# A change to a kernel

A Trainium2 kernel in raw Bass. Each change is traced through the code before it is run; then its result is given, and at the end why.

## The inputs

The reference program's inputs, by name, type and shape:

~~~text
x: float32 [4, 128, 512]
ctx_512: float32 [4, 2048, 256]
L0_xattn_Wq: float32 [512, 512]
L0_xattn_bq: float32 [512]
L0_xattn_Wk: float32 [256, 512]
L0_xattn_bk: float32 [512]
L0_xattn_Wv: float32 [256, 512]
L0_xattn_bv: float32 [512]
L0_attn_D: float32 [512]
L0_attn_Lambda_re: float32 [64]
L0_attn_Lambda_im: float32 [64]
L0_attn_log_dt: float32 [512]
L0_attn_W_re: float32 [512, 64]
L0_attn_W_im: float32 [512, 64]
L0_ffn_w_gate: float32 [512, 8]
L0_ffn_b_gate: float32 [8]
L0_ffn_W1: float32 [8, 512, 2048]
L0_ffn_b1: float32 [8, 2048]
L0_ffn_W2: float32 [8, 2048, 512]
L0_ffn_b2: float32 [8, 512]
~~~

## The kernel

This version passes the check below. Parts that the changes do not touch are left out, as marked.

~~~python
from contextlib import ExitStack
import concourse.bass as bass
from concourse import mybir
F32 = mybir.dt.float32
F32R = mybir.dt.float32r
I32 = mybir.dt.int32
U32 = mybir.dt.uint32
ALU = mybir.AluOpType
ACT = mybir.ActivationFunctionType
AX = mybir.AxisListType.X
P = 128
NB, LQ, D = 4, 128, 512
LK, DC = 2048, 256
NS = 64
NE, DM = 8, 2048
DCH, CCH, MCH = D // P, DC // P, DM // P
KCH = LK // P
NQ = 4
# ... lines 19 to 34 stand in the diff
TABLES = {}
_at = 0
for _name, _n in (("ident", P), ("ones", P), ("cos_f", P), ("sin_f", P), ("cos_t", P), ("sin_t", P),
                  ("pick", P + BL - 1), ("own", HG), ("token", NB), ("earlier", P), ("iota", P), ("blocks", NB), ("rank_e", NE),
                  ("before_e", (NE + 1) * NE)):
# ... lines 40 to 46 stand in the diff
T0, T1, T2, O_BANK = 4, 5, 6, 7
H_BANK, T_BANK, Y_BANK = (4, 5), (6, 7), 0
FILLS = [(S_BANK[d], ("wqk", d)) for d in range(DCH)]
FILLS += [((T0, T1, T2, O_BANK)[b], ("xnT", b)) for b in range(NB)] + [(S_BANK[3], ("bias",))]
# ... lines 51 to 72 left out
def perceiver_layer(nc, x, ctx, ctx_turned, wq_t, wkb_t, bkq, wv, bv, log_dt, w_ri, lam, d_skip,
                    w_gate, b_gate, w1, b1, w2, b2, times, tables, out):
    sorted_rows = nc.dram_tensor("sorted_rows", ((NB + 1) * P, D + 2), F32, kind="Internal").ap()
    with ExitStack() as stack:
        def sb(name, shape, dt=F32):
            return stack.enter_context(nc.sbuf_tensor(name, shape, dt))
        def sem(name):
            return stack.enter_context(nc.semaphore(name))
        bank = stack.enter_context(nc.psum_tensor("bank", [P, 8, 512], F32))
# ... lines 82 to 91 stand in the diff
        hbuf = sb("hbuf", [P, 1024])
        late = sb("late", [P, 5 * D])
        kfreq = late[:, 0:2 * D].rearrange("p (k h) -> p k h", k=2)
        wri = late[:, 2 * D:4 * D].rearrange("p (k h) -> p k h", k=2)
        dt_sb = late[:, 4 * D:5 * D]
        xs_t = late[:].rearrange("p (c n) -> p c n", c=DCH)
        small_at = next_at()
        small = sb("small", [P, 1024])
        tab = sb("tab", [P, TABLE_COLS])
# ... lines 101 to 105 left out
        ident, ones = table("ident"), table("ones")
# ... lines 107 to 131 left out
        def steps_of(first, last):
            return slice(HG * first, HG * last)
        wk_at = 4 * D - DCH * WK
        wk_sb = late[:, wk_at:4 * D].rearrange("p (e c) -> p e c", e=DCH)
        spectra = [[half[:, i * D:(i + 1) * D] for i in range(4)] for half in (work[:, 2048:4096], probs)]
        xn2_t = wri[:, 1, :].rearrange("p (c n) -> p c n", c=DCH)
        wv_sb = hbuf[:].rearrange("p (c n) -> p c n", c=CCH)
        round_v = small[:].rearrange("p (a h) -> p a h", h=D)
        by_group = small[:].rearrange("p (g n) -> p g n", n=2 * HG)
# ... lines 141 to 158 stand in the diff
        _next = [0]
        def col(n):
            _next[0] += n
            assert _next[0] <= COLS
            return cols[:, _next[0] - n:_next[0]]
        lam_c, decay, times_c = col(2), col(1), col(AH + BL + 3)
        step_l, phase_c = times_c[:, 0:AH + BL], times_c[:, AH + BL:]
        step_mag, step_ph = col(AH + BL), step_l
        bn6, mv = col(6), col(2 * NB)
        rstd, var_eps, m_half = col(NB), col(NB), col(NB)
        bkq_sb = col(2 * DCH).rearrange("p (e k) -> p e k", k=2)
        bkq_prod, bkq_sum = col(DCH), col(1)
        qbias, wqb, q_bk = col(3), col(DCH), col(NB)
        row_stats, nbias = col(2 * NB * NQ), col(NB)
        qmax, rsum = row_stats[:, 0:NB * NQ], row_stats[:, NB * NQ:]
# ... lines 174 to 179 stand in the diff
            return tab[:, rt0 + i:rt0 + i + n]
        lmax = route(0, 4)
        lsub = route(4, 32).rearrange("p (b e) -> p b e", e=NE)
# ... lines 183 to 187 left out
        prob = x_ext[:, :, D:D + 1].rearrange("p b o -> p (b o)")
# ... lines 189 to 191 left out
        nwin = tab[:, rt1 + 32:rt1 + 40]
# ... lines 193 to 201 left out
        win_i = icols[:, 0:NE + 1]
        off_i = icols[:, 9:17]
# ... lines 204 to 207 left out
        filled = [sem(f"bank{k}_filled") for k in range(8)]
        drained = [sem(f"bank{k}_drained") for k in range(8)]
        place_loaded = [sem(f"place{k}_loaded") for k in range(NSLOT)]
# ... lines 211 to 218 left out
        b2_loaded = [sem(f"b2_{i}_loaded") for i in range(NB2)]
# ... lines 220 to 232 left out
        xn1_ready, bkq_ready, rmax_ready = sem("xn1_ready"), sem("bkq_ready"), sem("rmax_ready")
        u_ready, xn2_ready = sem("u_ready"), sem("xn2_ready")
        xn2_hi_ready, xn2_lo_ready = sem("xn2_hi_ready"), sem("xn2_lo_ready")
# ... lines 236 to 254 stand in the diff
            b, n = FILL_NO[what]
            eng.wait_ge(filled[b], n)
        def after_read(eng, what):
            b, n = FILL_NO[what]
            eng.wait_ge(drained[b], n)
        def may_fill(eng, what):
            b, n = FILL_NO[what]
            if n > 1:
                eng.wait_ge(drained[b], n - 1)
            return bank[:, b, :]
        def did_fill(ins, what):
            ins.then_inc(filled[FILL_NO[what][0]], 1)
        def may_read(eng, what):
            after_fill(eng, what)
            return bank[:, FILL_NO[what][0], :]
        def did_read(ins, what):
            ins.then_inc(drained[FILL_NO[what][0]], 1)
        def sorted_tokens(eng, c, copy):
# ... lines 273 to 307 stand in the diff
            sp.dma_start(dt_sb, log_dt.partition_broadcast(P)).then_inc(params_loaded, 16)
            sp.dma_start(wk_sb, wkb_t.rearrange("(e p) c -> p e c", p=P)).then_inc(qk_loaded, 16)
            def load_wq(d):
                sp.dma_start(wq_sb[:, :, d * P:(d + 1) * P],
                             wq_t[:, d * P:(d + 1) * P].rearrange("(e p) c -> p e c", p=P)).then_inc(wq_loaded[d], 16)
            def load_x(b):
                sp.dma_start(x_sb[:, b, :], x[b * P:(b + 1) * P, :]).then_inc(x_loaded[b], 16)
# ... lines 315 to 322 left out
            sp.dma_start(tab[:], tables).then_inc(tab_loaded, 16)
            def load_turned(b):
                sp.dma_start(ctx_t[b], ctx_turned[b].rearrange("(c p) n -> p c n", p=P)) \
                    .then_inc(place_loaded[2 * (b % 2)], 16)
            def load_context(b):
                sp.dma_start(ring[:, 2 * (b % 2) + 1, :], ctx[b].rearrange("(p k) c -> p (k c)", p=P)) \
                    .then_inc(place_loaded[2 * (b % 2) + 1], 16)
            load_turned(0)
            load_context(0)
            sp.dma_start(wv_sb, wv.rearrange("(c p) n -> p c n", p=P)).then_inc(wv_loaded, 16)
# ... lines 333 to 335 left out
            sp.dma_start(wri, w_ri.rearrange("k n h -> n k h")).then_inc(wri_loaded, 16)
            sp.dma_start(d_sb, d_skip).then_inc(d_loaded, 16)
            after_fill(sp, ("s", 0, NQ - 1))
            load_turned(2)
            after_fill(sp, ("s", 1, NQ - 1))
            load_turned(3)
            after_fill(sp, ("pv", 0))
            load_context(2)
            after_fill(sp, ("pv", 1))
# ... lines 345 to 351 stand in the diff
                else:
                    src = w2[e].rearrange("(m p) n -> p m n", p=P)[:, (u - 2) * 8:(u - 1) * 8, :]
                    dst = place.rearrange("p (m n) -> p m n", m=8)
# ... lines 355 to 382 stand in the diff
            act.dma_start(lam_c, lam).then_inc(params_loaded, 16)
            act.dma_start(times_c, times).then_inc(params_loaded, 16)
            act.dma_start(bkq_sb, bkq.rearrange("(e p) k -> p e k", p=P)).then_inc(bkq_loaded, 16)
            act.dma_start(wg_sb[:], w_gate.rearrange("(c p) e -> p c e", p=P)).then_inc(gate_loaded, 16)
            act.dma_start(bg_sb[:], b_gate.partition_broadcast(P)).then_inc(gate_loaded, 16)
# ... lines 388 to 401 left out
            def a_sines(i):
                act.wait_ge(a_phase_ready, 2 * i + 2)
                sines = a_tab[:, :, steps_of(max(4 * i, 1), 4 * i + 4)]
                act.activation(sines, sines, ACT.Sin, scale=-TWO_PI).then_inc(a_sin_ready, 1)
            def b_sines(i):
                act.wait_ge(b_turned_ready, 2 * i + 2)
                sines = b_sin1[:, max(4 * i, 1):4 * i + 4, :]
                act.activation(sines, sines, ACT.Sin, scale=-TWO_PI).then_inc(b_sin_ready, 1)
                act.wait_ge(half_ready, 2)
                sines = b_sin2[:, max(4 * i, 1):4 * i + 4, :]
                act.activation(sines, sines, ACT.Sin, scale=-TWO_PI, bias=quarter).then_inc(b_sin_ready, 1)
# ... lines 413 to 436 left out
            def softmax_exp(b, j):
# ... lines 438 to 442 left out
                did_read(act.activation(probs[:, j * 512:(j + 1) * 512], src, ACT.Exp,
                                        bias=nbias[:, b:b + 1], accum_out=rsum[:, NQ * b + j:NQ * b + j + 1]),
# ... lines 445 to 450 left out
            def a_magnitudes(first, last):
                act.wait_ge(step_mag_ready, 1)
                for step in range(first, last):
# ... lines 454 to 457 left out
                    ins = act.activation(a_mags[i][:, :, steps_of(k, k + 1)], heads(dt_sb), ACT.Exp,
                                         scale=step_mag[:, step:step + 1])
# ... lines 460 to 524 left out
            act.activation(pick_r[:], table("pick"), ACT.Identity).then_inc(pick_ready, 1)
# ... lines 526 to 534 left out
            def rows_high(b):
                act.wait_ge(xn2_ready, b + 1)
                act.activation(xn2_hi[b], xn2[:, b, :], ACT.Identity).then_inc(xn2_hi_ready, 1)
# ... lines 538 to 540 left out
            after_fill(act, ("k3", 1))
            act.dma_start(b1_sb, b1).then_inc(bias_loaded, 16)
            act.wait_ge(lsub_ready, 1)
            act.activation(lexp, lsub, ACT.Exp).then_inc(lexp_ready, 1)
            act.wait_ge(windows_ready, 2)
            bounds = [act.value_load(win_i[0:1, e:e + 1], min_val=0, max_val=MAXW) for e in range(2)]
# ... lines 547 to 616 stand in the diff
            def link(ins):
                steps[0] += 1
                ins.then_inc(dve_step, 1)
                dve.wait_ge(dve_step, steps[0])
            dve.memset(m_half, -0.5).then_inc(half_ready, 1)
            dve.memset(quarter, TWO_PI / 4).then_inc(half_ready, 1)
            dve.wait_ge(dt_ready, 2)
            dve.tensor_scalar(step_mag, step_l, decay, -1.0, ALU.mult, ALU.mult).then_inc(step_mag_ready, 1)
            dve.tensor_scalar(step_ph, step_l, lam_c[:, 1:2], 1.0 / TWO_PI, ALU.mult, ALU.mult) \
                .then_inc(step_ph_ready, 1)
            def phases(turns, whole, n, ready):
# ... lines 628 to 631 left out
                dve.tensor_tensor(turns, whole, turns, ALU.subtract).then_inc(ready, 1)
            def a_phases(i):
                first, last = max(2 * i, 1), 2 * i + 2
                phases(a_tab[:, :, steps_of(first, last)], by_group[:, :, steps_of(0, last - first)], i + 1, a_phase_ready)
            def b_phases(i):
                first, last = max(2 * i, 1), 2 * i + 2
                phases(b_sin1[:, first:last, :], round_v[:, 0:last - first, :], AH // 2 + i + 1, b_phase_ready)
            def b_turned(i):
                dve.wait_ge(b_phase_ready, i + 1)
                dve.wait_ge(rows_sent, 32)
                here = b_sin1[:, max(2 * i, 1):2 * i + 2, :]
                dve.scalar_tensor_tensor(out=b_sin2[:, max(2 * i, 1):2 * i + 2, :], in0=here, scalar=-0.25, in1=here,
                                         op0=ALU.is_lt, op1=ALU.add).then_inc(b_turned_ready, 1)
# ... lines 645 to 669 left out
            dve.tensor_reduce(bkq_sum, bkq_prod, AX, ALU.add).then_inc(bkq_ready, 1)
# ... lines 671 to 691 left out
            def row_bias(b):
                link(dve.tensor_reduce(rmax, qmax[:, NQ * b:NQ * b + NQ], AX, ALU.max))
                link(dve.tensor_tensor(rmax_q, rmax, q_bk[:, b:b + 1], ALU.add))
                dve.tensor_tensor(nbias[:, b:b + 1], q_bk[:, b:b + 1], rmax_q, ALU.subtract).then_inc(rmax_ready, 1)
            def a_table(i):
# ... lines 697 to 699 left out
                rows = a_tab[:, :, steps_of(4 * i + first, 4 * i + 4)]
                dve.tensor_tensor(rows, rows, a_mags[i][:, :, steps_of(first, 4)], ALU.mult).then_inc(a_mags_used, 1)
# ... lines 702 to 709 left out
            def b_sum(i):
                rows = fine(i)
                return dve.tensor_tensor(b_sin1[:, rows, :], b_sin1[:, rows, :], b_sin2[:, rows, :], ALU.add)
            def b_table(i):
                rows = fine(i)
# ... lines 715 to 724 left out
                did_read(dve.tensor_tensor(dst, src[:, :, :, two, :], own, ALU.mult), ("k1", f))
# ... lines 726 to 735 left out
                did_read(dve.tensor_copy(k_time, src), ("k2",))
# ... lines 737 to 871 left out
            def rows_low(b):
                dve.wait_ge(xn2_hi_ready, b + 1)
                dve.wait_ge(xn2_ready, b + 1)
                dve.tensor_tensor(xn2_lo[b], xn2[:, b, :], xn2_hi[b], ALU.subtract).then_inc(xn2_lo_ready, 1)
# ... lines 876 to 893 left out
            dve.tensor_tensor(lsub, logits, per_e(lmax), ALU.subtract).then_inc(lsub_ready, 1)
# ... lines 895 to 898 left out
            for b in range(NB):
                link(dve.tensor_tensor(seq_before[:, b + 1, :], seq_before[:, b, :], seq_counts[:, b, :], ALU.add))
            counts = seq_before[:, NB, :]
            did_read(dve.tensor_tensor(slot_e, seq_before[:, 0:NB, :], ranks, ALU.add), ("route",))
# ... lines 903 to 909 stand in the diff
            link(dve.tensor_reduce(slot, slot_e, AX, ALU.add))
            link(dve.tensor_tensor(slot_k, slot.unsqueeze(2).to_broadcast([P, NB, NB]),
                                   table("blocks").unsqueeze(1).to_broadcast([P, NB, NB]), ALU.subtract))
            for b in range(NB):
                dve.tensor_tensor(onehot[:, b, :].rearrange("p (k s) -> p k s", k=NB),
                                  table("iota").unsqueeze(1).to_broadcast([P, NB, P]),
                                  slot_k[:, b, :].unsqueeze(2).to_broadcast([P, NB, P]), ALU.is_equal) \
                    .then_inc(onehot_ready, 1)
            link(dve.tensor_scalar(nwin, nwin, ROUND, None, ALU.add))
            link(dve.tensor_scalar(nwin, nwin, ROUND, None, ALU.subtract))
            link(dve.tensor_tensor(cum_prod, before, nwin.unsqueeze(1).to_broadcast([P, NE + 1, NE]), ALU.mult))
            link(dve.tensor_reduce(cum9, cum_prod, AX, ALU.add))
            dve.tensor_copy(win_i, cum9).then_inc(windows_ready, 1)
# ... lines 923 to 992 stand in the diff
                tiles = slice(0, NB) if k == 1 else slice((k - 2) % NB, (k - 2) % NB + 1)
                pool.wait_ge(var_ready, k)
                pool.tensor_tensor(rstd[:, tiles], var_eps[:, tiles], m_half[:, tiles], ALU.pow) \
# ... lines 996 to 999 left out
            for i in range(2):
                rows = slice(i * P // 2, (i + 1) * P // 2)
                pool.dma_start(sorted_rows[NB * P:, :][rows], pad_rows[rows]).then_inc(rows_sent, 16)
# ... lines 1003 to 1007 left out
            for b in range(NB):
                pool.wait_ge(xn1_ready, b + 1)
                pool.dma_start(x_sb[:, b, :], bv.partition_broadcast(P), accum_op=ALU.add).then_inc(bias_added_to[b], 16)
            for k in range(1, 2 * NB + 1):
                inverse_root(k + 1)
            pool.wait_ge(rows_ready, 2)
            pool.wait_ge(prob_ready, 1)
            for b in range(NB):
                pool.indirect_dma_start(sorted_rows, bass.IndirectOffsetOnAxis(ap=row_i[:, b:b + 1], axis=0),
# ... lines 1017 to 1041 stand in the diff
                return slice(c * P, (c + 1) * P)
            def keep_warm(n, row):
                for _ in range(n):
                    pe.matmul(bank[:, O_BANK, 0:row.shape[1]], row[:, 0:P], row, start=True, stop=True)
# ... lines 1046 to 1085 left out
            def scores(b, j):
                dst = may_fill(pe, ("s", b, j))
                if j == 0:
                    pe.wait_ge(place_loaded[2 * (b % 2)], 16 * (b // 2 + 1))
# ... lines 1090 to 1101 left out
            def probs_context(b, quarters=range(NQ)):
                for j in quarters:
                    if j == 0:
                        may_fill(pe, ("pv", b))
                        pe.wait_ge(place_loaded[2 * (b % 2) + 1], 16 * (b // 2 + 1))
# ... lines 1107 to 1119 left out
            def kernel_in_time():
# ... lines 1121 to 1124 left out
                pe.wait_ge(k_hi_ready, K1 // 2)
                for half in (k_hi, k_lo):
                    if half is k_lo:
                        pe.wait_ge(k_lo_ready, K1 // 2)
# ... lines 1129 to 1234 left out
            def sorting(c, batches):
                for b in batches:
                    dst = may_fill(pe, ("xs", c)) if b == 0 else bank[:, S_BANK[c], :]
                    pe.wait_ge(onehot_ready, b + 1)
                    pe.wait_ge(xn2_lo_ready, b + 1)
                    pe.matmul(dst, xn2_hi[b][:, col_slice(c)], onehot[:, b, :], start=b == 0, stop=False)
                    ins = pe.matmul(dst, xn2_lo[b][:, col_slice(c)], onehot[:, b, :], start=False, stop=b == NB - 1)
                if b == NB - 1:
                    did_fill(ins, ("xs", c))
# ... lines 1244 to 1287 stand in the diff
                pe.wait_ge(drained[b], FILL_COUNT[b])
# ... lines 1289 to 1307 stand in the diff
    def put(name, value):
        lo, hi = TABLES[name]
# ... lines 1310 to 1312 left out
    put("ident", np.eye(P))
# ... lines 1314 to 1370 left out
~~~

## The check

Each version is built for the chip and then run in the instruction-level simulator with its race detector on. The run must end, and the outputs must be finite and agree with the reference within bounds. A version can fail by a data race, a semaphore race, a deadlock, NaN or inf, wrong values, a read of memory that it has not written, or a refusal by the build. The simulator fills memory that was never written with NaN and refuses most reads of bytes that still belong to an earlier tile.

## Change 1, to the kernel above

~~~diff
--- before.py
+++ after.py
@@ -19,16 +19,15 @@
 KPQ = KCH // NQ
 AH, BL = 16, 8
 HG = P // AH
-MAXW = NE + (NB * LQ - NE) // P
-HB_CH = 4
+CT = 4
+TW = P // CT
+MAXW = NE + (NB * LQ - NE) // TW
 NB2 = 2
-NSLOT = 8
-NSPLIT = 4
-BLOCKS = (("h", 0), ("h", 1), ("h", 2), ("o", 0), ("h", 3), ("o", 1), ("o", 2), ("o", 3))
-PARTS = 2 * len(BLOCKS)
-WHOLE = (6, 14, 15)
-HALVED = PARTS - len(WHOLE)
+RING = 10
+NSLOT = RING + 1
 UNITS = 4
+HN = 1024 // CT
+HC = HN // P
 EPS = 1e-5
 ROUND = 1.5 * 2.0 ** 23
 TWO_PI = 6.283185307179586
@@ -40,7 +39,7 @@
     TABLES[_name] = (_at, _at + _n)
     _at += _n
 TABLE_COLS = _at
-COLS = 148
+COLS = 152
 K1 = 16
 WK = DC + 4
 S_BANK = [0, 1, 2, 3]
@@ -82,10 +81,12 @@
         def next_at():
             return -(-nc.sbuf_base // 32) * 32
         ring_at = next_at()
-        ring = sb("ring", [P, NSLOT + 2, 4096])
+        ring = sb("ring", [P, RING, 4096])
         x_ext = sb("x_ext", [P, NB, D + 2])
         x_sb = x_ext[:, :, 0:D]
-        x_rows_w = x_ext[:, 0, :]
+        x_rows_w = x_ext[0:TW, 0, :]
+        y_part = [x_ext[0:TW, k, 0:D] for k in (1, 2)]
+        y_sum = x_ext[0:TW, 3, 0:D]
         work_at = next_at()
         work = sb("work", [P, 4096])
         hbuf_at = next_at()
@@ -141,18 +142,16 @@
         pad_rows = work[:, 0:D + 2]
         k_time = small[:, 0:D]
         b1_sb = small[:, 0:NE * MCH].rearrange("p (e c) -> p e c", e=NE)
-        y_out = small[:, 512:1024]
-        b2_sb = [work[:, i * D:(i + 1) * D] for i in range(NB2)]
-        hid = [work[:, 2048 + i * D:2560 + i * D] for i in range(2)]
-        w_hi = nc.alloc_sbuf_tensor_at("w_hi", [P, NSPLIT, 2, 512], F32R, offset=ring_at + NSLOT * 16384)
-        w_lo = nc.alloc_sbuf_tensor_at("w_lo", [P, NSPLIT, 2, 512], F32R, offset=ring_at + (NSLOT + 1) * 16384)
-        x_hi = nc.alloc_sbuf_tensor_at("x_hi", [P, DCH, P], F32R, offset=work_at + 3072 * 4)
-        x_lo = nc.alloc_sbuf_tensor_at("x_lo", [P, DCH, P], F32R, offset=work_at + 3584 * 4)
+        xw = small[:, NE * MCH:NE * MCH + DCH * TW].rearrange("p (c n) -> p c n", c=DCH)
+        y_out = small[0:TW, 512:1024]
+        b2_sb = [tab[0:TW, P + i * D:P + (i + 1) * D] for i in range(NB2)]
+        hid = [hbuf[:, i * HN:(i + 1) * HN] for i in range(2)]
+        h_t = [hbuf[:, (2 + i) * HN:(3 + i) * HN].rearrange("p (c j n) -> p c j n", c=HC, j=CT) for i in range(2)]
+        w_hi = nc.alloc_sbuf_tensor_at("w_hi", [P, 4, 2, 512], F32R, offset=ring_at + 8 * 16384)
+        w_lo = nc.alloc_sbuf_tensor_at("w_lo", [P, 4, 2, 512], F32R, offset=ring_at + 9 * 16384)
         k_hi = w_hi[:].rearrange("p a b n -> p (a b) n")
         k_lo = nc.alloc_sbuf_tensor_at("k_lo", [P, BL, D], F32R, offset=ring_at + 6 * 16384)
         pick_r = nc.alloc_sbuf_tensor_at("pick_r", [P, P + BL - 1], F32R, offset=small_at + 512 * 4)
-        h_hi = nc.alloc_sbuf_tensor_at("h_hi", [P, 2, HB_CH, P], F32R, offset=hbuf_at)
-        h_lo = nc.alloc_sbuf_tensor_at("h_lo", [P, 2, HB_CH, P], F32R, offset=work_at + 1024 * 4)
         xn2_hi = [w_hi[:, 2 + b // 2, b % 2, :] for b in range(NB)]
         xn2_lo = [w_lo[:, 2 + b // 2, b % 2, :] for b in range(NB)]
         onehot = nc.alloc_sbuf_tensor_at("onehot", [P, NB, D], F32R, offset=work_at)
@@ -174,6 +173,8 @@
         rmax, rmax_q, rtot = col(1), col(1), col(1)
         quarter = col(1)
         spare = row_stats
+        row_cols = col(3)[0:TW]
+        row_prob, row_token, out_token = row_cols[:, 0:1], row_cols[:, 1:2].bitcast(U32), row_cols[:, 2:3].bitcast(U32)
         logits = tab[:, TABLES["pick"][0]:TABLES["pick"][0] + NB * NE].rearrange("p (b e) -> p b e", e=NE)
         rt0 = TABLES["cos_f"][0]
         def route(i, n):
@@ -236,19 +237,20 @@
         hot_ready, lsub_ready, lexp_ready = sem("hot_ready"), sem("lsub_ready"), sem("lexp_ready")
         windows_ready, rows_ready = sem("windows_ready"), sem("rows_ready")
         onehot_ready, pad_ready = sem("onehot_ready"), sem("pad_ready")
-        x_hi_ready, xw_ready = sem("x_hi_ready"), sem("xw_ready")
-        parts_used = sem("parts_used")
-        hi_ready, lo_ready = sem("hi_ready"), sem("lo_ready")
-        h_copied = [sem(f"h{p}_copied") for p in range(2)]
-        t_filled = [sem(f"t{p}_filled") for p in range(2)]
-        h_relu = [sem(f"h{p}_relu") for p in range(2)]
-        h_hi_ready = [sem(f"h{p}_hi_ready") for p in range(2)]
-        h_lo_ready = [sem(f"h{p}_lo_ready") for p in range(2)]
-        y_copied, y_added, rows_sent = sem("y_copied"), sem("y_added"), sem("rows_sent")
+        xw_ready = sem("xw_ready")
+        stages_done = sem("stages_done")
+        h_copied = [sem(f"h{s}_copied") for s in range(2)]
+        t_filled = [sem(f"t{s}_filled") for s in range(2)]
+        h_biased = [sem(f"h{s}_biased") for s in range(2)]
+        h_relu = [sem(f"h{s}_relu") for s in range(2)]
+        y_moved, y_part_ready, y_summed = sem("y_moved"), sem("y_part_ready"), sem("y_summed")
+        y_ready, rows_sent = sem("y_ready"), sem("rows_sent")
         sorted_sent, prob_ready = sem("sorted_sent"), sem("prob_ready")
-        x_rows_loaded, x_rows_ready = sem("x_rows_loaded"), sem("x_rows_ready")
+        x_rows_loaded, x_rows_used = sem("x_rows_loaded"), sem("x_rows_used")
         def weight_place(j):
-            return (0, 2, 1, 3, 4, 5, 7, 6)[j % NSLOT]
+            return (0, 2, 1, 3, 4, 5, 7, 6, 8, 9, 10)[j % NSLOT]
+        def weight_room(j):
+            return ring[:, weight_place(j), :] if weight_place(j) < RING else work[:]
         def weight_count(j):
             return j // NSLOT + (3 if weight_place(j) < NB else 1)
         def after_fill(eng, what):
@@ -273,35 +275,12 @@
             src = may_read(eng, ("xs", c))
             did_read(copy(xs_t[:, c, 0:NB * P], src), ("xs", c))
         def window_row(offset, i):
-            return nc.s_assert_within(offset + i * P, 0, NB * P,
+            return nc.s_assert_within(offset + i * TW, 0, NB * P,
                                       skip_runtime_bounds_check_because="windows cover only the tokens there are")
-        def unit_of(e, n):
-            what, i = BLOCKS[n // 2]
-            return UNITS * e + (0 if what == "h" else 2) + i // 2
-        def weight_part(e, n):
-            what, i = BLOCKS[n // 2]
-            g = n % 2
-            half = ring[:, weight_place(unit_of(e, n)), :]
-            if what == "h":
-                half = half.rearrange("p (d m) -> p d m", d=DCH)
-                return half[:, 2 * g:2 * g + 2, (i % 2) * 512:(i % 2 + 1) * 512]
-            m = HB_CH * (i % 2) + 2 * g
-            return half.rearrange("p (m n) -> p m n", m=8)[:, m:m + 2, :]
-        def wait_block(eng, w, what, i):
-            back = i < 0
-            n = 2 * BLOCKS.index((what, i % 4)) + 2
-            eng.wait_ge(parts_used, PARTS * w + n + (0 if back else PARTS))
-        def halved(n):
-            return n + 1 - len([m for m in WHOLE if m <= n])
-        def block_may_copy(eng, p, w, k):
-            wait_block(eng, w, "h", 2 * k + p)
-            if p == 0 or k == 1:
-                eng.wait_ge(h_lo_ready[p], 2 * w + k + 1 if p == 0 else w + 2)
-            before = 2 * k + p - 2
-            if not {2 * BLOCKS.index(("o", before % 4)) + g for g in range(2)}.isdisjoint(WHOLE):
-                wait_block(eng, w, "o", before)
-        def block_may_relu(eng, p, w, k):
-            eng.wait_ge(t_filled[p], 2 * w + k + 2)
+        def first_layer(e, s):
+            return weight_room(UNITS * e + s).rearrange("p (d m) -> p d m", d=DCH)
+        def second_layer(e, s):
+            return weight_room(UNITS * e + 2 + s).rearrange("p (m n) -> p m n", m=8)
         block = stack.enter_context(nc.Block())
         @block.sync
         def _(sp):
@@ -345,7 +324,7 @@
             load_context(3)
             def load_unit(j):
                 e, u = divmod(j, UNITS)
-                place = ring[:, weight_place(j), :]
+                place = weight_room(j)
                 if u < 2:
                     src = w1[e].rearrange("(d p) m -> p d m", p=P)[:, :, u * 1024:(u + 1) * 1024]
                     dst = place.rearrange("p (d m) -> p d m", d=DCH)
@@ -355,28 +334,29 @@
                 sp.dma_start(dst, src).then_inc(place_loaded[weight_place(j)], 16)
             for j in range(NSLOT):
                 after_fill(sp, (("s", 2, NQ - 1), ("s", 3, NQ - 1), ("pv", 2), ("pv", 3), ("k1", K1 - 1), ("k1", K1 - 1),
-                                ("k1", K1 - 1), ("k2",))[j])
+                                ("k1", K1 - 1), ("k2",), ("xs", DCH - 1), ("xs", DCH - 1),
+                                ("xs", DCH - 1))[j])
                 load_unit(j)
             sp.wait_ge(windows_ready, 1)
+            sp.wait_ge(rows_ready, 2)
+            sp.wait_ge(prob_ready, 1)
             last = [sp.value_load(win_i[0:1, e + 1:e + 2], min_val=0, max_val=MAXW) for e in range(NE)]
             def load_b2(e):
-                sp.dma_start(b2_sb[e % NB2], b2[e].partition_broadcast(P)).then_inc(b2_loaded[e % NB2], 16)
+                sp.dma_start(b2_sb[e % NB2], b2[e].partition_broadcast(TW)).then_inc(b2_loaded[e % NB2], 16)
             def next_b2(e):
-                sp.wait_ge(y_added, last[e] + 1)
+                sp.wait_ge(x_rows_used, last[e] + 1)
                 sp.wait_ge(b2_loaded[e % NB2], 16 * (e // NB2 + 1))
                 load_b2(e + NB2)
-            after_fill(sp, ("xs", DCH - 1))
             for e in range(NB2):
                 load_b2(e)
             for j in range(NSLOT, NE * UNITS):
                 e, u = divmod(j - NSLOT, UNITS)
                 if u == 0 and e > 0:
                     next_b2(e - 1)
-                block = BLOCKS.index(("h" if u < 2 else "o", 2 * (u % 2) + 1))
-                sp.wait_ge(parts_used, PARTS * last[e] + 2 * block + 2)
+                sp.wait_ge(stages_done, UNITS * last[e] + u + 1)
                 sp.wait_ge(place_loaded[weight_place(j)], 16 * (weight_count(j) - 1))
                 load_unit(j)
-            for e in range((NE * UNITS - NSLOT) // UNITS - 1, NE - NB2):
+            for e in range((NE * UNITS - 1 - NSLOT) // UNITS, NE - NB2):
                 next_b2(e)
         @block.scalar
         def _(act):
@@ -547,70 +527,39 @@
             offset = act.value_load(off_i[0:1, 0:1], min_val=0, max_val=NB * P)
             for c in range(0, DCH, 2):
                 sorted_tokens(act, c, lambda dst, src: act.activation(dst, src, ACT.Identity))
-            def split_high(e, w, n):
-                unit = unit_of(e, n)
-                act.wait_ge(place_loaded[weight_place(unit)], 16 * weight_count(unit))
-                act.wait_ge(parts_used, PARTS * (w + 1) + n - NSPLIT + 1)
-                if n == 2:
-                    after_fill(act, ("xs", DCH - 1))
-                act.activation(w_hi[:, n % NSPLIT, :, :], weight_part(e, n), ACT.Identity).then_inc(hi_ready, 1)
-            def outputs_copy(w):
-                act.wait_ge(parts_used, PARTS * w + PARTS)
-                act.wait_ge(rows_sent, 16 * w + 16)
+            def load_rows(first_row, w):
+                act.wait_ge(x_rows_used, w + 1)
                 act.wait_ge(sorted_sent, 16 * NB)
-                act.wait_ge(x_rows_ready, w + 1)
-                act.activation(y_out, bank[:, Y_BANK, :], ACT.Identity, scale=x_rows_w[:, D:D + 1]).then_inc(y_copied, 1)
-            def block_copy(w, k):
-                block_may_copy(act, 0, w, k)
-                act.activation(hid[0], bank[:, H_BANK[0], :], ACT.Identity).then_inc(h_copied[0], 1)
-            def block_relu(e, w, k):
-                block_may_relu(act, 0, w, k)
-                for i in range(HB_CH):
-                    m = 2 * HB_CH * k + i
-                    ins = act.activation(hid[0][:, i * P:(i + 1) * P], bank[:, T_BANK[0], i * P:(i + 1) * P], ACT.Relu,
-                                         bias=b1_sb[:, e, m:m + 1])
-                ins.then_inc(h_relu[0], 1)
-            def block_high(w, i):
-                p, k = i % 2, i // 2
-                act.wait_ge(h_relu[p], 2 * w + k + 2)
-                wait_block(act, w, "o", i - 2 if p == 0 else i - 4)
-                act.activation(h_hi[:, p, :, :], hid[p].rearrange("p (m s) -> p m s", m=HB_CH), ACT.Identity) \
-                    .then_inc(h_hi_ready[p], 1)
+                act.dma_start(x_rows_w, sorted_rows[bass.ds(first_row, TW), :]).then_inc(x_rows_loaded, 16)
+            def outputs_moved(w):
+                act.wait_ge(stages_done, UNITS * w + UNITS)
+                act.wait_ge(sorted_sent, 16 * NB)
+                for k in range(1, CT):
+                    act.wait_ge(y_summed, CT * w + (CT, CT - 1, CT + 2)[k - 1])
+                    act.activation(y_part[(k - 1) % 2], bank[k * TW:(k + 1) * TW, Y_BANK, :], ACT.Identity) \
+                        .then_inc(y_part_ready, 1)
+            def hidden_copied(w, s):
+                act.wait_ge(stages_done, UNITS * w + UNITS + 1 + s)
+                act.activation(hid[s], bank[:, H_BANK[s], 0:HN], ACT.Identity).then_inc(h_copied[s], 1)
             act.wait_ge(bias_loaded, 16)
             act.wait_ge(rows_sent, 32)
+            for c in range(DCH):
+                after_read(act, ("xs", c))
+            act.wait_ge(pad_ready, 1)
             for e in range(NE):
                 if e > 0:
                     bounds.append(act.value_load(win_i[0:1, e + 1:e + 2], min_val=0, max_val=MAXW))
                     offset = act.value_load(off_i[0:1, e:e + 1], min_val=0, max_val=NB * P)
                 with act.If(bounds[e] < bounds[e + 1]):
                     with act.Fori(bounds[e], bounds[e + 1]) as w:
-                        split_high(e, w, 0)
-                        for c in range(DCH):
-                            after_read(act, ("xs", c))
-                        act.wait_ge(pad_ready, 1)
-                        x_win = xs_t[:, :, bass.ds(window_row(offset, w - bounds[e]), P)]
-                        act.activation(x_hi[:], x_win, ACT.Identity).then_inc(x_hi_ready, 1)
-                        for n in range(1, 4):
-                            split_high(e, w, n)
-                        outputs_copy(w)
-                        for n in range(4, 6):
-                            split_high(e, w, n)
-                        block_copy(w, 0)
-                        for n in (7,):
-                            split_high(e, w, n)
-                        block_relu(e, w, 0)
-                        block_high(w, 0)
-                        for n in range(8, 10):
-                            split_high(e, w, n)
-                        block_high(w, 1)
-                        for n in range(10, 12):
-                            split_high(e, w, n)
-                        block_copy(w, 1)
-                        for n in range(12, 14):
-                            split_high(e, w, n)
-                        block_relu(e, w, 1)
-                        block_high(w, 2)
-            outputs_copy(bounds[NE])
+                        first_row = window_row(offset, w - bounds[e])
+                        act.wait_ge(stages_done, UNITS * w + 2)
+                        act.activation(xw, xs_t[:, :, bass.ds(first_row, TW)], ACT.Identity).then_inc(xw_ready, 1)
+                        outputs_moved(w)
+                        load_rows(first_row, w)
+                        hidden_copied(w, 0)
+                        hidden_copied(w, 1)
+            outputs_moved(bounds[NE])
         @block.vector
         def _(dve):
             steps = [0]
@@ -903,7 +852,7 @@
             before = table("before_e").rearrange("p (e f) -> p e f", f=NE)
             link(dve.tensor_tensor(cum_prod, before, counts.unsqueeze(1).to_broadcast([P, NE + 1, NE]), ALU.mult))
             link(dve.tensor_reduce(off9, cum_prod, AX, ALU.add))
-            dve.tensor_scalar(nwin, counts, P / 2 - 0.5, 1.0 / P, ALU.add, ALU.mult)
+            dve.tensor_scalar(nwin, counts, TW / 2 - 0.5, 1.0 / TW, ALU.add, ALU.mult)
             after_read(dve, ("route",))
             link(dve.tensor_tensor(slot_e, slot_e, off9[:, 0:NE].unsqueeze(1).to_broadcast([P, NB, NE]), ALU.add))
             link(dve.tensor_tensor(slot_e, slot_e, hot, ALU.mult))
@@ -923,70 +872,60 @@
             dve.tensor_copy(off_i, off9[:, 0:NE]).then_inc(windows_ready, 1)
             dve.tensor_copy(row_i, slot).then_inc(rows_ready, 1)
             dve.tensor_copy(token, table("token")).then_inc(rows_ready, 1)
-            one_ahead = [*h_copied, *t_filled, *h_relu, *h_lo_ready, y_added, x_rows_ready]
-            for i, s in enumerate(one_ahead + PARTS * [parts_used]):
+            dve.memset(row_cols, 0.0).then_inc(x_rows_used, 1)
+            one_ahead = UNITS * [stages_done] + CT * [y_summed]
+            for i, s in enumerate(one_ahead):
                 dve.memset(spare[:, i:i + 1], 0.0).then_inc(s, 1)
             dve.wait_ge(lexp_ready, 1)
             link(dve.tensor_reduce(psum_e, lexp, AX, ALU.add))
             dve.reciprocal(prob, psum_e).then_inc(prob_ready, 1)
             dve.memset(xs_t[:, :, NB * P:], 0.0).then_inc(pad_ready, 1)
             dve.wait_ge(windows_ready, 2)
-            bounds = [dve.value_load(win_i[0:1, 0:1], min_val=0, max_val=MAXW)]
-            bounds.append(dve.value_load(win_i[0:1, 1:2], min_val=0, max_val=MAXW))
-            offset = dve.value_load(off_i[0:1, 0:1], min_val=0, max_val=NB * P)
+            bounds = [dve.value_load(win_i[0:1, e:e + 1], min_val=0, max_val=MAXW) for e in range(2)]
             for c in range(1, DCH, 2):
                 sorted_tokens(dve, c, dve.tensor_copy)
             dve.wait_ge(bias_loaded, 16)
-            def block_copy(w, k):
-                block_may_copy(dve, 1, w, k)
-                dve.tensor_copy(hid[1], bank[:, H_BANK[1], :]).then_inc(h_copied[1], 1)
-            def block_relu(e, w, k):
-                block_may_relu(dve, 1, w, k)
-                for i in range(HB_CH):
-                    m = HB_CH * (2 * k + 1) + i
-                    ins = dve.tensor_scalar(hid[1][:, i * P:(i + 1) * P], bank[:, T_BANK[1], i * P:(i + 1) * P],
-                                            b1_sb[:, e, m:m + 1], 0.0, ALU.add, ALU.max)
-                ins.then_inc(h_relu[1], 1)
-            def block_low(w, i):
-                p, k = i % 2, i // 2
-                dve.wait_ge(h_hi_ready[p], 2 * w + k + 1 if p == 0 else w + 1)
-                dve.tensor_tensor(h_lo[:, p, :, :], hid[p].rearrange("p (m s) -> p m s", m=HB_CH), h_hi[:, p, :, :],
-                                  ALU.subtract).then_inc(h_lo_ready[p], 1)
-            def low_part(e, w, n):
-                dve.wait_ge(hi_ready, HALVED * w + halved(n))
-                dve.tensor_tensor(w_lo[:, n % NSPLIT, :, :], weight_part(e, n), w_hi[:, n % NSPLIT, :, :],
-                                  ALU.subtract).then_inc(lo_ready, 1)
-            def bias_added(e, w):
+            after_read(dve, ("xs", 0))
+            def hidden_relu(e, w, s):
+                bias = b1_sb[:, e, 8 * s:8 * s + 8].rearrange("p (j c) -> p c j", j=CT).unsqueeze(3)
+                dve.wait_ge(t_filled[s], w + 1)
+                src = bank[:, T_BANK[s], 0:HN].rearrange("p (c j n) -> p c j n", c=HC, j=CT)
+                dve.tensor_tensor(h_t[s], src, bias.to_broadcast([P, HC, CT, TW]), ALU.add).then_inc(h_biased[s], 1)
+                dve.wait_ge(h_biased[s], w + 1)
+                dve.tensor_scalar(h_t[s], h_t[s], 0.0, None, ALU.max).then_inc(h_relu[s], 1)
+            def outputs_summed(w):
+                dve.wait_ge(rows_sent, 16 * w + 16)
+                dve.tensor_copy(out_token, row_token)
+                for k in range(CT):
+                    dve.wait_ge(y_summed, CT * w + CT + k)
+                    if k == 0:
+                        dve.wait_ge(stages_done, UNITS * w + UNITS)
+                        src = bank[0:TW, Y_BANK, :]
+                    else:
+                        dve.wait_ge(y_part_ready, (CT - 1) * w + k)
+                        src = y_part[(k - 1) % 2]
+                    dve.scalar_tensor_tensor(out=y_out if k == CT - 1 else y_sum, in0=src, scalar=row_prob, in1=y_sum,
+                                             op0=ALU.mult, op1=ALU.add).then_inc(y_summed, 1)
+            def rows_biased(e, w):
+                dve.wait_ge(y_summed, CT * w + 2 * CT)
                 dve.wait_ge(x_rows_loaded, 16 * w + 16)
                 dve.wait_ge(b2_loaded[e % NB2], 16 * (e // NB2 + 1))
-                dve.scalar_tensor_tensor(out=x_rows_w[:, 0:D], in0=b2_sb[e % NB2], scalar=x_rows_w[:, D:D + 1],
-                                         in1=x_rows_w[:, 0:D], op0=ALU.mult, op1=ALU.add).then_inc(x_rows_ready, 1)
+                dve.tensor_copy(row_prob, x_rows_w[:, D:D + 1])
+                dve.tensor_copy(row_token, x_rows_w[:, D + 1:D + 2].bitcast(U32))
+                dve.scalar_tensor_tensor(out=y_sum, in0=b2_sb[e % NB2], scalar=x_rows_w[:, D:D + 1],
+                                         in1=x_rows_w[:, 0:D], op0=ALU.mult, op1=ALU.add).then_inc(x_rows_used, 1)
             for e in range(NE):
                 if e > 0:
                     bounds.append(dve.value_load(win_i[0:1, e + 1:e + 2], min_val=0, max_val=MAXW))
-                    offset = dve.value_load(off_i[0:1, e:e + 1], min_val=0, max_val=NB * P)
                 with dve.If(bounds[e] < bounds[e + 1]):
                     with dve.Fori(bounds[e], bounds[e + 1]) as w:
-                        x_win = xs_t[:, :, bass.ds(window_row(offset, w - bounds[e]), P)]
-                        low_part(e, w, 0)
-                        dve.wait_ge(x_hi_ready, w + 1)
-                        dve.tensor_tensor(x_lo[:], x_win, x_hi[:], ALU.subtract).then_inc(xw_ready, 1)
-                        for n in (1, 2, 3, 4, 5, 7):
-                            low_part(e, w, n)
-                        block_copy(w, 0)
-                        block_low(w, 0)
-                        block_relu(e, w, 0)
-                        for n in range(8, 10):
-                            low_part(e, w, n)
-                        block_low(w, 1)
-                        for n in range(10, 12):
-                            low_part(e, w, n)
-                        block_copy(w, 1)
-                        for n in range(12, 14):
-                            low_part(e, w, n)
-                        block_low(w, 2)
-                        block_relu(e, w, 1)
-                        bias_added(e, w)
+                        dve.wait_ge(x_rows_used, w + 1)
+                        outputs_summed(w)
+                        hidden_relu(e, w, 0)
+                        hidden_relu(e, w, 1)
+                        rows_biased(e, w)
+            dve.wait_ge(x_rows_used, bounds[NE] + 1)
+            outputs_summed(bounds[NE])
         @block.gpsimd
         def _(pool):
             def inverse_root(k):
@@ -1017,25 +956,14 @@
                                         x_ext[:, b, :], None).then_inc(sorted_sent, 16)
             pool.wait_ge(sorted_sent, 16 * NB)
             pool.wait_ge(windows_ready, 2)
-            bounds = [pool.value_load(win_i[0:1, 0:1], min_val=0, max_val=MAXW)]
-            for e in range(NE):
-                bounds.append(pool.value_load(win_i[0:1, e + 1:e + 2], min_val=0, max_val=MAXW))
-                offset = pool.value_load(off_i[0:1, e:e + 1], min_val=0, max_val=NB * P)
-                with pool.If(bounds[e] < bounds[e + 1]):
-                    with pool.Fori(bounds[e], bounds[e + 1]) as w:
-                        first_row = window_row(offset, w - bounds[e])
-                        pool.wait_ge(y_copied, w + 1)
-                        pool.wait_ge(rows_sent, 16 * w + 32)
-                        pool.dma_start(x_rows_w, sorted_rows[bass.ds(first_row, P), :]).then_inc(x_rows_loaded, 16)
-                        pool.wait_ge(x_rows_ready, w + 2)
-                        pool.wait_ge(y_copied, w + 2)
-                        pool.tensor_tensor(y_out, y_out, x_rows_w[:, 0:D], ALU.add).then_inc(y_added, 1)
-                        pool.wait_ge(y_added, w + 2)
-                        pool.tensor_tensor(rstd, m_half, m_half, ALU.mult)
-                        pool.indirect_dma_start(out, bass.IndirectOffsetOnAxis(ap=x_rows_w[:, D + 1:D + 2].bitcast(U32), axis=0),
-                                                y_out, None, bounds_check=NB * LQ - 1, oob_is_err=False) \
-                            .then_inc(rows_sent, 16)
-            pool.wait_ge(rows_sent, 16 * bounds[NE] + 32)
+            windows = pool.value_load(win_i[0:1, NE:NE + 1], min_val=0, max_val=MAXW)
+            with pool.Fori(0, windows) as w:
+                pool.wait_ge(y_summed, CT * w + 3 * CT)
+                pool.wait_ge(rows_sent, 16 * w + 32)
+                pool.tensor_tensor(rstd, m_half, m_half, ALU.mult)
+                pool.indirect_dma_start(out, bass.IndirectOffsetOnAxis(ap=out_token, axis=0), y_out, None,
+                                        bounds_check=NB * LQ - 1, oob_is_err=False).then_inc(rows_sent, 16)
+            pool.wait_ge(rows_sent, 16 * windows + 32)
         @block.tensor
         def _(pe):
             def col_slice(c):
@@ -1244,44 +1172,38 @@
             for batches in (range(0, 2), range(2, NB)):
                 for c in range(DCH):
                     sorting(c, batches)
-            def products(e, w, what, i, dst, rows, start, stop, low_rows, high_rows):
-                for g in range(2):
-                    n = 2 * BLOCKS.index((what, i)) + g
-                    if n in WHOLE:
-                        unit = unit_of(e, n)
+            def hidden(e, w, s, chunks):
+                unit = UNITS * e + s
+                for d in chunks:
+                    if d == 0:
                         pe.wait_ge(place_loaded[weight_place(unit)], 16 * weight_count(unit))
-                        terms = [(hid[i % 2][:, col_slice(2 * g + c)], weight_part(e, n)[:, c, :]) for c in range(2)]
-                    else:
-                        high_rows()
-                        pe.wait_ge(hi_ready, HALVED * w + halved(n))
-                        terms = [(rows(x, 2 * g + c), part[:, n % NSPLIT, c, :])
-                                 for x, part in ((0, w_hi), (1, w_hi), (0, w_lo)) for c in range(2)]
-                    for q, (kept, moved) in enumerate(terms):
-                        if n not in WHOLE and q == 2:
-                            low_rows()
-                        if n not in WHOLE and q == 4:
-                            pe.wait_ge(lo_ready, HALVED * w + halved(n))
-                        ins = pe.matmul(dst, kept, moved,
-                                        start=start and g == 0 and q == 0, stop=stop and g == 1 and q == len(terms) - 1)
-                    ins.then_inc(parts_used, 1)
-            def hidden(e, w, i):
-                p, k = i % 2, i // 2
-                pe.wait_ge(h_copied[p], 2 * w + k + 1)
-                products(e, w, "h", i, bank[:, H_BANK[p], :], lambda x, d: (x_hi, x_lo)[x][:, d, :], True, True,
-                         lambda: pe.wait_ge(xw_ready, w + 1), lambda: pe.wait_ge(x_hi_ready, w + 1))
-            def turn_hidden(w, i):
-                p, k = i % 2, i // 2
-                pe.wait_ge(h_copied[p], 2 * w + k + 2)
-                pe.wait_ge(h_relu[p], 2 * w + k + 1)
-                for c in range(HB_CH):
-                    ins = pe.transpose(bank[:, T_BANK[p], col_slice(c)], hid[p][:, col_slice(c)], ident)
-                ins.then_inc(t_filled[p], 1)
-            def output(e, w, i):
-                p, k = i % 2, i // 2
-                low = 2 * w + k + 2 if p == 0 else w + 2
-                pe.wait_ge(h_relu[p], 2 * w + k + 2)
-                products(e, w, "o", i, bank[:, Y_BANK, :], lambda x, c: (h_hi, h_lo)[x][:, p, c, :], i == 0, i == 3,
-                         lambda: pe.wait_ge(h_lo_ready[p], low), lambda: pe.wait_ge(h_hi_ready[p], low - 1))
+                        if s == 0:
+                            pe.wait_ge(xw_ready, w + 1)
+                    for j in range(CT):
+                        ins = pe.matmul(bank[j * TW:(j + 1) * TW, H_BANK[s], 0:HN], xw[:, d, :],
+                                        first_layer(e, s)[:, d, j * HN:(j + 1) * HN], start=d == 0, stop=d == DCH - 1)
+                if d == DCH - 1:
+                    ins.then_inc(stages_done, 1)
+            def turn_hidden(w, s):
+                pe.wait_ge(h_copied[s], w + 1)
+                for c in range(HC):
+                    ins = pe.transpose(bank[:, T_BANK[s], col_slice(c)], hid[s][:, col_slice(c)], ident)
+                ins.then_inc(t_filled[s], 1)
+            def output(e, w, s, chunks):
+                unit = UNITS * e + 2 + s
+                for c in chunks:
+                    if c == 0:
+                        pe.wait_ge(place_loaded[weight_place(unit)], 16 * weight_count(unit))
+                        pe.wait_ge(h_relu[s], w + 1)
+                        if s == 0:
+                            pe.wait_ge(y_summed, CT * w + CT + 1)
+                            pe.wait_ge(y_part_ready, (CT - 1) * w + CT - 1)
+                    for j in range(CT):
+                        ins = pe.matmul(bank[j * TW:(j + 1) * TW, Y_BANK, :], h_t[s][:, c, j, :],
+                                        second_layer(e, s)[:, HC * j + c, :],
+                                        start=s == 0 and c == 0, stop=s == 1 and c == HC - 1)
+                if c == HC - 1:
+                    ins.then_inc(stages_done, 1)
             pe.wait_ge(windows_ready, 2)
             bounds = [pe.value_load(win_i[0:1, e:e + 1], min_val=0, max_val=MAXW) for e in range(NE + 1)]
             for b in range(8):
@@ -1289,19 +1211,14 @@
             for e in range(NE):
                 with pe.If(bounds[e] < bounds[e + 1]):
                     with pe.Fori(bounds[e], bounds[e + 1]) as w:
-                        hidden(e, w, 0)
-                        hidden(e, w, 1)
+                        hidden(e, w, 0, (0, 1, 2, 3))
+                        hidden(e, w, 1, (0, 1))
                         turn_hidden(w, 0)
-                        hidden(e, w, 2)
+                        hidden(e, w, 1, (2, 3))
+                        output(e, w, 0, (0,))
                         turn_hidden(w, 1)
-                        pe.wait_ge(y_copied, w + 1)
-                        output(e, w, 0)
-                        hidden(e, w, 3)
-                        turn_hidden(w, 2)
-                        output(e, w, 1)
-                        turn_hidden(w, 3)
-                        output(e, w, 2)
-                        output(e, w, 3)
+                        output(e, w, 0, (1,))
+                        output(e, w, 1, (0, 1))
 def shape_tables():
     import numpy as np
     t = np.zeros((P, TABLE_COLS), np.float32)
~~~

### Trace

1. The diff, hunk by hunk.
 - Constants: windows shrink from 128 to `TW = 32` rows, `MAXW` = 8 + 504//32 = 23, `RING = 10`, `NSLOT = 11`, `HN = 256`, `HC = 2`. COLS goes from 148 to 152.
 - Buffers: `ring` keeps 10 places. `x_ext` is split on partitions 0:32 into `x_rows_w` (plane 0), `y_part` (planes 1 and 2) and `y_sum` (plane 3). `b2_sb` moves into `tab`, `hid`/`h_t` into `hbuf`, `xw` into `small`. `row_cols` is new.
 - Semaphores: the split semaphores go; `stages_done`, `h_biased`, `y_moved`, `y_part_ready`, `y_summed`, `y_ready`, `x_rows_used` come.
 - Sync: 11 first loads, new b2 gates, unit reuse by `stages_done`.
 - Scalar: `load_rows`, `outputs_moved`, `hidden_copied`, the `xw` copy.
 - Vector: `nwin` scale, initial increments, relu, sums, bias.
 - Pool: one loop over all windows. Tensor: column-tiled `hidden`, `output`, new order.

2. Is a weight place reloaded too early? Place 10 is `work[:]`. Unit 10 waits `("xs", DCH - 1)`; `sorting` runs chunk 3 last in its second pass, so the `onehot` reads in `work` are done. Units 8 and 9 cover `w_hi`/`w_lo`, which hold `xn2_hi`/`xn2_lo`, behind the same wait. Reuse: j = 11 gives e=0, u=0 and waits 4·last[0]+1. Four initial increments plus four per window make the last window's stage 0 reach 4+4(last-1)+1 = 4·last+1. j = 31 gives e=5, u=0: 4·last[5]+1. Counts agree, and `weight_count` for place 10 is j//11+1, at its first load 1.

3. b2 refills: j-11 = 4, 8, 12, 16, 20 call `next_b2(0)` to `next_b2(4)`; the tail range(5, 6) calls `next_b2(5)`. Experts 2 to 7 are all loaded. `x_rows_used` starts at 1 and gains one per window in the instruction that reads b2, so `last[e] + 1` is right.

4. Does b2 in `tab` columns 128 to 1151 overwrite live tables? `ident` at 0:128 survives. The load comes after `rows_ready` 2, `prob_ready` 1 and the xs fill, so the token copy, iota compares and softmax are behind it. The placement of `icols` is in left-out lines; nothing printed puts it in the overwritten part.

5. PE against the hidden banks. `hidden` at w writes four column strips in bank 4 or 5, each with its own start in its own quadrant; the Trainium skill's PSUM page clears bits per bank and written quadrant, so strips do not clear each other. ACT reads after `stages_done` 4w+5 and 4w+6, matching h0 and h1. `turn_hidden` waits `h_copied` w+1, and the next window's writes follow it on PE. The transposed layout is (j, n) per c; source column j·256+c·128 is chunk 8s+2j+c, which both the bias slice and `second_layer[HC*j+c]` use. This closes.

6. `xw` at w waits `stages_done` 4w+2; window w-1's hidden 1 gives 4+4(w-1)+2 = 4w+2. `h_t` is rewritten after `t_filled` w+1, and those transposes follow all of the prior window's outputs on PE. Closed.

7. The output ring. `y_summed` starts at 4. ACT for k=3 reuses `y_part[0]` at 4w+6, after k=0 and k=1 are summed; k=1 and k=2 wait 4w+4 and 4w+3, both covered by the prior round. PE's first output waits `y_summed` 4w+5 (strip 0 read) and `y_part_ready` 3w+3 (strips 1 to 3 read). DVE and ACT read bank 0 in different quadrants, so no collision. Pool at w waits 4w+12, which is round w+1 complete; DVE round w waits `rows_sent` 16w+16, the scatter of window w-2. For w=0 that is below the 32 already posted by the pad rows. Counts agree.

8. Round 0 is a dummy round. With `row_prob` = 0 from the memset, `y_sum` keeps its value, and bank 0 holds finite token data from xs 0 after `after_read(dve, ("xs", 0))`. No NaN follows from the printed values. But what does that round write into?

9. `y_sum = x_ext[0:TW, 3, 0:D]`. The pool engine issues, for b = 0..3, `pool.indirect_dma_start(sorted_rows, ..., x_ext[:, b, :], None).then_inc(sorted_sent, 16)`, after `rows_ready` 2 and `prob_ready` 1. The b=3 DMA reads precisely those bytes. Is the DVE's first write to `y_sum` ordered behind it?

10. DVE after `prob_ready`, in order: memset of the `xs_t` pad, `windows_ready` 2 (its own), the xs copies, `bias_loaded` 16 (the b1 load), `after_read` of xs 0, `x_rows_used` 1 (its own memset). In `outputs_summed(0)`: `rows_sent` 16 (already 32 from the pads, before the sorted DMAs), then for k=0 `y_summed` 4 and `stages_done` 4, both met by initial memsets. Then `scalar_tensor_tensor(out=y_sum, ...)` goes out. None of these increments comes from `sorted_sent` or from anything after it.

11. Could another engine carry the order across? ACT waits `sorted_sent` 64 in `outputs_moved` before its first `y_part` write, and DVE meets `y_part_ready` only at k=1, after the k=0 write. PE's xs fills depend on `onehot` and `xn2_lo`, not on the sorted rows. SP does not wait on `sorted_sent`. Pool waits on it, but signals nothing to DVE before its first scatter. The removed `bias_added` waited `x_rows_loaded` before DVE wrote `x_ext`; the new first write does not. So the write at k=0 and the DMA read of plane 3 have no order. The value written equals the old one, since the scalar is zero, but the accesses still overlap in bytes.

12. Remaining places. `nwin` = (count+15.5)/32 rounded: count 1 gives 1, 32 gives 1, 33 gives 2 (1.52), 0 gives 0. A 32-column window ending past 512 stays inside the 640 columns of `xs_t`, whose pad ACT waits for. Space shrinks at the ring, and `cols` grows by four columns. `row_prob` is copied ahead of the instruction that increments `x_rows_used`, which the next round waits on.

13. Weighing: counts, layouts and PSUM quadrants close. The unordered pair is the vector engine's first `y_sum` write against the scatter's read of `x_ext[:, 3, :]`; it lies on the ordinary path, and no printed wait closes it. Since the bytes do not change, wrong values would not come first; the race detector is expected to stop it as a data race.

Verdict before the run: it fails with a data race (chance of passing: 14 in 100).

### Result

The version failed with a data race.

~~~text
RaceCondition: Single-core race (core 0)
WRITE(x_ext) without proper synchronization with prior op READ(x_ext) that updates sorted_sent to 64, but this WRITE only waited on sorted_sent >= 0. The prior op is SDMA packets on SWDGE queue 0 (qPoolDynamic) engines 0,1,2,3,4,5,6,7,8,9,10,11,12,13,14,15 (#9 on engine 0).
Prior Instruction I-2414 :  PL DMACopy out=[dt.float32@sorted_rows_set:[[514, 640], [1, 514]]] in=[dt.float32@x_ext_set+1542:[[2056, 128], [1, 514]], dt.uint32@icols_set+20:[[24, 128], [1, 1]], R[Pool_last_index_2412]] queue=qPoolDynamic mode=Copy oob_is_err=True cce_op=AluOpType.bypass single_packet=False ant_dge_precooked=False  update:S[sorted_sent]+=16
Current Instruction I-1756 : DVE TensorScalarPtr wait:S[stages_done]>=R[DVE_tmp_1752] out=[dt.float32@x_ext_set+1542:[[2056, 32], [1, 512]]] in=[dt.float32@bank_set:[[4096, 32], [1, 512]], dt.float32@cols_set+144:[[152, 32], [1, 1]], dt.float32@x_ext_set+1542:[[2056, 32], [1, 512]]] op0=AluOpType.mult reverse0=False op1=AluOpType.add reverse1=False apply_transpose=False is_tensor_scalar_addr=False is_scalar_tensor_tensor=True is_tensor_tensor_scan=False negate_second_output=False  update:S[y_summed]++1
~~~

## Trying a fix

Steps 9 to 11 found this fault. I-2414 is the b=3 scatter reading `x_ext` from element 1542, 3·514; I-1756 is the k=0 write of `y_sum`. Its `sorted_sent` count is 0, where 64 is needed. DVE must wait for `16 * NB` before its first round.

~~~diff
--- before.py
+++ after.py
@@ -887,4 +887,5 @@
             dve.wait_ge(bias_loaded, 16)
             after_read(dve, ("xs", 0))
+            dve.wait_ge(sorted_sent, 16 * NB)
             def hidden_relu(e, w, s):
                 bias = b1_sb[:, e, 8 * s:8 * s + 8].rearrange("p (j c) -> p c j", j=CT).unsqueeze(3)
~~~

The wait stands before every call of `outputs_summed`, including the one after the loops, and 64 counts all four scatters. Pool needs `rows_ready` 2 and `prob_ready` 1 from DVE, both posted earlier in its program, so no cycle appears. ACT already waits for 64 before touching planes 0 to 2. No buffer or semaphore is added. The remaining risk is a second fault in the new window loop that this race hid, though its printed counts close. Chance of passing: 82 in 100.

The patched version failed with a data race.

~~~text
RaceCondition: Single-core race (core 0)
WRITE(cols) without proper synchronization with prior op WRITE(cols) which is Pool instruction #29, but this WRITE is only synchronized with Pool instructions through #24.
Prior Instruction I-2442 :  PL TensorTensor wait:S[rows_sent]>=R[Pool_tmp_2439] out=[dt.float32@cols_set+68:[[152, 128], [1, 4]]] in=[dt.float32@cols_set+76:[[152, 128], [1, 4]], dt.float32@cols_set+76:[[152, 128], [1, 4]]] op=AluOpType.mult 
[cut]
~~~

### A second try, on top of the first

The first race no longer shows; its cause and patch stand, and a second fault shows that it hid. The message is cut before its current instruction. I-2442 is `pool.tensor_tensor(rstd, m_half, m_half, ALU.mult)`: `cols_set+68` with four columns is `rstd`, `cols_set+76` is `m_half`. No printed later line but this one writes `rstd`, so the second write is likely its next iteration. The old loop waited for `y_added` at `w + 2`, which Pool's own later add had raised, and so ordered each write behind its predecessor. The change removed that. `y_summed` comes from DVE, and `rows_sent` marks the scatter's completion, not the multiply's, which increments nothing. The repair gives the multiply a completion count on the unused `y_moved` and waits for it before the scatter, keeping the multiply in place.

~~~diff
--- before.py
+++ after.py
@@ -962,5 +962,6 @@
                 pool.wait_ge(y_summed, CT * w + 3 * CT)
                 pool.wait_ge(rows_sent, 16 * w + 32)
-                pool.tensor_tensor(rstd, m_half, m_half, ALU.mult)
+                pool.tensor_tensor(rstd, m_half, m_half, ALU.mult).then_inc(y_moved, 1)
+                pool.wait_ge(y_moved, w + 1)
                 pool.indirect_dma_start(out, bass.IndirectOffsetOnAxis(ap=out_token, axis=0), y_out, None,
                                         bounds_check=NB * LQ - 1, oob_is_err=False).then_inc(rows_sent, 16)
~~~

Pool's loop runs `w` from 0, and each multiply adds one, so `w + 1` is exactly its own completion; the next multiply then follows an observed one. Pool is the only printed user of `y_moved`, so neither a deadlock nor a semaphore race should arise. The semaphore already exists and takes no new space. The race stopped the run in the window loop, so a fault further on, or wrong values at the end, could still show. Chance of passing: 80 in 100.

The patched version passed the check.

The pass confirms both orders in the simulator: the first `y_sum` write after the four scatters, and each `rstd` multiply after the one before it. The second message was cut before its current instruction, so that it was the next multiply is borne out by this pass, not read from the message. The patched version was not run on a chip. Both waits cure the reported races. The `y_moved` wait stands one line earlier than the next multiply needs, so it also holds each scatter behind its own multiply; before the multiply, a wait for the previous count would also serve.

## Why change 1 failed

Before an engine writes a buffer that a DMA reads, it must be ordered after the DMA's reads, here by its full completion count. The message shows that rule, and the Trainium skill's DMA page names the completion semaphore, at its full increment, as the ordering that a kernel has. In the passing kernel `x_rows_loaded` carried it, raised by a DMA that Pool issued after its own wait for 64.

The second rule is the one that the race detector applied to Pool's repeated writes: the later write needs an explicit drain, or an observed completion of the earlier write or of a later compute instruction on Pool; the completion of the scatter issued after it, which Pool observed in `rows_sent`, did not serve. The Trainium skill's GPSIMD page says that completion gates what waits on the semaphore, not the next Pool instruction. The hazard it describes is between different cores; here each core rewrites its own partitions in order, with the same product of `m_half`, and no printed later line reads `rstd`. The second wait therefore gives the check its order and changes no value.

On a chip the pair looks harmless: `row_prob` is 0 and the bank holds finite token data, so each byte is rewritten with an equal value, and the real change in `rows_biased` follows `y_part_ready`, which ACT raises after `sorted_sent` 64. Not run.

The trace in hindsight. Steps 9 to 11 decided the first failure, and its message confirms them. No step looked at Pool's repeated `rstd` write, the second fault, which the first one hid.

One false step. Step 12: "Space shrinks at the ring". The old ring had `NSLOT + 2` = 8 + 2 = 10 places and the new one has `RING` = 10, so its size is unchanged, as step 1 itself says.

Step 4 rested on a left-out line for `icols`; the message's separate `icols_set` tensor supports it. The first result confirms the unordered pair but does not test the later rounds, the weight reuse or the PSUM strips; the patched version's pass speaks for those only in the simulator.

To carry over. When a buffer that a DMA still reads is reused as an accumulator, follow the waits before its first write, including a dummy first round whose counters are preset, since a wait that comes one step later protects only the later writes. When a loop's semaphores are replaced, also check what ordered each engine's own repeated writes.
